# A change to a kernel

A Trainium2 kernel in raw Bass. Each change is traced through the code before it is run; then its result is given, and at the end why.

## The inputs

The reference program's inputs, by name, type and shape:

~~~text
x: float32 [32, 128, 128]
ctx_1024: float32 [32, 128, 128]
mask_Bx1xSxS2_ff0: float32 [32, 1, 128, 128]
mask_Bx1xSxS2_ik1: int32 [32, 1, 128, 128]
L0_xattn_wo_w: float32 [128, 128]
L0_xattn_wo_b: float32 [128]
L0_ffn_Wr: float32 [128, 8]
L0_ffn_br: float32 [8]
L0_ffn_W1: float32 [8, 128, 512]
L0_ffn_b1: float32 [8, 512]
L0_ffn_W2: float32 [8, 512, 128]
L0_ffn_b2: float32 [8, 128]
L1_xattn_wq: float32 [128, 128]
L1_xattn_wk: float32 [128, 128]
L1_xattn_wv: float32 [128, 128]
L1_xattn_wo: float32 [128, 128]
L1_xattn_bq: float32 [128]
L1_xattn_bk: float32 [128]
L1_xattn_bv: float32 [128]
L1_xattn_bo: float32 [128]
L1_ffn_clip_x: float32 [1]
L1_ffn_clip_down: float32 [1]
L1_ffn_w_gate: float32 [352, 128]
L1_ffn_w_up: float32 [352, 128]
L1_ffn_w_down: float32 [128, 352]
L2_xattn_Wq: float32 [128, 128]
L2_xattn_bq: float32 [128]
L2_xattn_Wk: float32 [128, 128]
L2_xattn_bk: float32 [128]
L2_xattn_Wv: float32 [128, 128]
L2_xattn_bv: float32 [128]
L2_xattn_Wo: float32 [128, 128]
L2_xattn_bo: float32 [128]
L2_ffn_slot_init: float32 [64, 128]
L2_ffn_slot_scale: float32 [64, 1]
L2_ffn_w1: float32 [64, 256]
L2_ffn_b1: float32 [64]
L2_ffn_w2: float32 [64, 64]
L2_ffn_b2: float32 [64]
L2_ffn_gru_wih: float32 [384, 128]
L2_ffn_gru_whh: float32 [384, 128]
L2_ffn_gru_bih: float32 [384]
L2_ffn_gru_bhh: float32 [384]
L2_ffn_wv: float32 [128, 128]
L2_ffn_bv: float32 [128]
L2_ffn_wo: float32 [128, 128]
L2_ffn_bo: float32 [128]
L2_ffn_tau: float32 [1]
L3_xattn_Wq: float32 [128, 1024]
L3_xattn_Wkv: float32 [128, 2048]
L3_xattn_Wout: float32 [1024, 128]
L3_xattn_bout: float32 [128]
L3_ffn_sw1: float32 [128, 256]
L3_ffn_sw2: float32 [128, 256]
L3_ffn_sw3: float32 [256, 128]
L3_ffn_ew1: float32 [8, 128, 256]
L3_ffn_ew2: float32 [8, 128, 256]
L3_ffn_ew3: float32 [8, 256, 128]
L3_ffn_rw: float32 [128, 8]
L3_ffn_rb: float32 [8]
~~~

## The kernel

This version passes the check below. Parts that the changes do not touch are left out, as marked.

~~~python
from contextlib import ExitStack
import concourse.bass as bass
import numpy as np
from concourse import mybir
F32 = mybir.dt.float32
BF16 = mybir.dt.bfloat16
F16 = mybir.dt.float16
I32 = mybir.dt.int32
ALU = mybir.AluOpType
ACT = mybir.ActivationFunctionType
AX = mybir.AxisListType.X
RMAX = bass.bass_isa.ReduceOp.max
P = 128
B, S, D = 32, 128, 128
G = 4
NG = B // G
T = G * S
H = 16
DH = D // H
DH3 = 64
IC3 = H * DH3 // P
BLK = 8
NU = G * H // BLK
# ... lines 24 to 30 left out
SLOTS, TOPS, HR = 64, 8, 64
EPS = 1e-5
MAGIC = 1.5 * 2.0 ** 23
QMAX = 127.0
NEG = -1.0e30
W_COLS = [("ident", 128), ("wo0", 128), ("wr0", E0), ("b2_0", 128),
# ... lines 37 to 41 left out
R_COLS = [("br0", E0), ("wo_b0", D), ("bv1", D), ("bo1", D), ("bv2", D), ("bo2", D), ("b2s", SLOTS),
          ("bih", 3 * D), ("bhh", 3 * D), ("bvs", D), ("bos", D), ("bout3", D), ("rb3", E3),
          ("clip_x", 1), ("clip_down", 1), ("tau", 1)]
def places(cols):
    at, out = 0, {}
    for name, n in cols:
        out[name] = (at, n)
        at += n
    return out, at
W_AT, W_N = places(W_COLS)
R_AT, R_N = places(R_COLS)
NT = 2 * T // P + E0 - 1
NQ = (NT + 3) // 4
PB = 2 * G
NP = NG // 2
NT0 = 2 * PB * S // P + E0 - 1
NQ0 = (NT0 + 3) // 4
NWS = 4
WT0 = 2 * HID0 + C0
TURN = NWS * WT0
TURN_BACK = TURN + NT0 * D
BACK = TURN_BACK + 12 * D
CONST = BACK + 2 * G * D
RANK_CONST = P + 24 + 8
GATE_T = CONST + RANK_CONST
INDEX = GATE_T + T
# ... lines 68 to 70 left out
SHARED = 4 * IC3 * D
# ... lines 72 to 77 left out
def build(nc, x_d, ctx_d, ctxT_d, mask0_d, mask1_d, w_d, r_d, rank_d, we0_d, we3_d, big3_d, wg_d, wu_d, wd_d, out_d):
    with ExitStack() as stack:
        def sb(name, shape, dt=F32):
            return stack.enter_context(nc.sbuf_tensor(name, shape, dt))
        def sem(name):
            return stack.enter_context(nc.semaphore(name))
# ... lines 84 to 87 left out
        rows = sb("rows", [P, R_N])
# ... lines 89 to 139 left out
        ps = stack.enter_context(nc.psum_tensor("ps", [P, 8, 512], F32))
        def W(name, p=P):
            a, n = W_AT[name]
            return w[0:p, a:a + n]
        def R(name):
            a, n = R_AT[name]
            return rows[:, a:a + n]
        def row_bcast(name, n):
            return R(name).unsqueeze(1).to_broadcast([P, n, R_AT[name][1]])
        def tiles(k, n=D):
            return ps[:, k, 0:G * n].rearrange("p (b n) -> p b n", b=G)
        ident = W("ident")
# ... lines 152 to 155 left out
        xs0 = big[:, TURN:TURN_BACK].rearrange("p (t d) -> p t d", t=NT0)
        ys0 = big[:, TURN_BACK:BACK].rearrange("p (q t d) -> p q t d", q=3, t=4)
        yg0 = big[:, BACK:CONST].rearrange("p (k d) -> p k d", k=2 * G)
        gateT = big[0:E0, GATE_T:GATE_T + T]
        xs_d = [nc.dram_tensor(f"sorted_in_{g}", (NT0 * P, D), F32).ap() for g in range(NP)]
        ys_d = [nc.dram_tensor(f"sorted_out_{g}", (NT0 * P, D), F32).ap() for g in range(NP)]
        class Sorting:
            def __init__(self, const, index, batches, tiles):
                self.batches, self.tiles = batches, tiles
                self.fillable = batches * S // P
                self.tri = big[:, const:const + P]
                self.iota = big[0:1, const + P:const + P + tiles]
                self.fills = big[:, const + P + 24:const + P + 24 + self.fillable]
                self.idx = big[:, index:index + 2 * batches].bitcast(I32)
                self.gab = big[:, index + 2 * batches:index + 4 * batches]
                self.tile_e = big[0:1, index + 4 * batches:index + 4 * batches + tiles].bitcast(I32)
        sort0 = [Sorting(CONST, INDEX + 64 * p, PB, NT0) for p in range(NP)]
# ... lines 173 to 179 left out
        h_d = [nc.dram_tensor(f"hidden_{g}", (P, NC1, T), F32).ap() for g in range(NG)]
# ... lines 181 to 192 left out
        xs_zeroed = sem("xs_zeroed")
        h_stored = sem("h_stored")
        counted = []
        def isem(name):
            s = sem(name)
            counted.append(s)
            return s
# ... lines 200 to 234 left out
        max_turned = isem("max_turned")
        scales = isem("scales")
        down_psum = isem("down_psum")
        steps = isem("steps")
        router_steps = isem("router_steps")
        def attention_sems(n, names):
            return {name: isem(f"{name}_{n}") for name in names}
        both_kinds = ["q_psum", "k_psum", "v_psum", "q_col", "k_col", "scores", "maxed", "exps", "transposed", "p_hi",
                      "p_lo", "pv", "o_recip", "normed", "oT_psum", "oT_ready", "out_psum", "bias_added"]
        att_a = attention_sems("a", both_kinds + ["q_ready", "masked", "o_read", "o_turned"])
        att_b = dict(att_a, **attention_sems("b", ["sums_turned", "p_normed", "k3_psum", "k3_col", "v_row", "chunk_added",
                                                   "row_psum", "row_added", "down_read", "q2_psum", "q2_col", "v2_psum",
                                                   "bias_bo2", "bias_bos", "bias_bout3"]))
        weights_loaded = [isem(f"weights_loaded_{n}") for n in range(NWS)]
        moe = {name: isem(f"moe_{name}") for name in
               ["sel", "rank", "index", "tiles", "scattered", "gathered", "sorted_loaded", "xT_psum", "xT", "turned_back",
                "stored", "first_added", "b2_added", "logits", "logit_row", "shifted", "gate_exp", "gates", "gateT_psum", "gateT", "hid_psum",
                "hid_act", "hid_dve", "expert", "combined", "b2_psum", "silu", "gated"]}
        slot = {name: isem(f"slot_{name}") for name in
                ["hid_psum", "hid", "logits", "logits_read", "shifted", "exps", "alpha", "in_psum", "in_ready", "wsum",
                 "xn_in", "gates_psum", "rz_in", "rz", "n_in", "n", "new", "newT_psum", "newT", "val_psum", "val",
                 "oT_psum", "oT", "out_psum", "out_read"]}
        def linker(v, semaphore):
            count = [0]
            def link(m):
                count[0] += 1
                m.then_inc(semaphore, 1)
                v.wait_ge(semaphore, count[0])
            return link
        def layernorm_stats_dve(v, f, n, x_number):
            if x_number:
                v.wait_ge(f.x_ready, x_number)
            for b in range(G):
                m = v.bn_stats(f.st[:, b, :], f.x[:, b, :])
            m.then_inc(f.ln_stats, 1)
            v.wait_ge(f.ln_stats, n)
            for b in range(G):
                m = v.bn_aggr(f.mv[:, b, :], f.st[:, b, :])
            m.then_inc(f.ln_mean, 1)
            v.wait_ge(f.ln_mean, n)
            v.tensor_scalar(f.ve[:, :], f.mv[:, :, 1], EPS, None, ALU.add).then_inc(f.ln_var, 1)
        def layernorm_pool(g, f, n):
            g.wait_ge(f.ln_var, n)
            g.tensor_tensor(f.rs[:, :], f.ve[:, :], half[:, :], ALU.pow).then_inc(f.ln_rstd, 1)
        def layernorm_apply_dve(v, f, n):
            v.wait_ge(f.ln_rstd, n)
            for b in range(G):
                m = v.tensor_scalar(f.y[:, b, :], f.x[:, b, :], f.mv[:, b, 0:1], f.rs[:, b:b + 1], ALU.subtract,
                                    ALU.mult)
            m.then_inc(f.y_ready, 1)
        def router_pe(pe, wr, bank, rows_T):
            for b in range(G):
                m = pe.matmul(ps[:, bank, b * E0:(b + 1) * E0], rows_T[:, b * S:(b + 1) * S], wr, start=True, stop=True)
            m.then_inc(moe["logits"], 1)
        def router_dve(v, link, bias, sel, bank=7, n=1):
            v.wait_ge(moe["logits"], n)
            v.tensor_tensor(lg[:, :, :], tiles(bank, E0), row_bcast(bias, G), ALU.add).then_inc(moe["logit_row"], 1)
            v.wait_ge(moe["logit_row"], n)
            other = lg[:, :, :].unsqueeze(2).to_broadcast([P, G, E0, E0])
# ... lines 294 to 304 left out
            link(v.tensor_reduce(sel, ca, AX, ALU.add))
            v.tensor_scalar(sel, sel, 2.0, None, ALU.is_lt).then_inc(moe["sel"], 1)
            v.wait_ge(moe["sel"], n)
        def router_gates_dve(v, link, sel, gate, n=1):
            v.wait_ge(moe["gate_exp"], n)
            link(v.tensor_tensor(gate, gate, sel, ALU.mult))
            link(v.tensor_reduce(gs[:, G:2 * G], gate, AX, ALU.add))
            link(v.reciprocal(gs[:, 2 * G:3 * G], gs[:, G:2 * G]))
            v.tensor_tensor(gate, gate, gs[:, 2 * G:3 * G].unsqueeze(2).to_broadcast([P, G, E0]),
                            ALU.mult).then_inc(moe["gates"], 1)
            v.wait_ge(moe["gates"], n)
        def router_act(a, gate, n=1):
            a.wait_ge(moe["shifted"], n)
            a.activation(gate, lg[:, :, :], ACT.Exp).then_inc(moe["gate_exp"], 1)
        def sorted_order(tiles):
            order = []
            for t in range(tiles + 2):
                if t < tiles and t % 4 == 0:
                    order.insert(max(0, len(order) - 2), ("turn", t // 4))
                if t < tiles:
                    order.append(("hidden", t))
                if t >= 2:
                    order.append(("output", t - 2))
                    if (t - 2) % 4 == 3 or t - 2 == tiles - 1:
                        order.append(("back", (t - 2) // 4))
            return order
        def quad(q, tiles=NT):
            return 4 * q, min(4 * q + 4, tiles)
        def rank_pe(pe, sort, picked, bank, n_sel):
            n = sort.batches
            pe.wait_ge(moe["sel"], n_sel)
            pe.matmul(ps[:, bank, 0:(n + 1) * E0], sort.tri, picked.rearrange("p b e -> p (b e)"), start=True, stop=False)
            for b in range(n):
                m = pe.matmul(ps[:, bank, (b + 1) * E0:(n + 1) * E0].rearrange("p (b e) -> p b e", e=E0), ones[:, :],
                              picked[:, b:b + 1, :].to_broadcast([P, n - b, E0]), start=False, stop=(b == n - 1))
            m.then_inc(moe["rank"], 1)
        def rank_dve(v, link, sort, picked, gate, bank, n):
            nb, nt, nf = sort.batches, sort.tiles, sort.fillable
# ... lines 343 to 353 left out
            total = ps[:, bank, nb * E0:(nb + 1) * E0]
            v.wait_ge(moe["rank"], n)
            link(v.tensor_tensor(filled, total.unsqueeze(2).to_broadcast([P, E0, nf]),
                                 sort.fills.unsqueeze(1).to_broadcast([P, E0, nf]), ALU.is_gt))
# ... lines 358 to 366 left out
            v.tensor_tensor(sort.idx[:, 0:nb], both, later, ALU.subtract)
            v.tensor_copy(sort.idx[:, nb:2 * nb], later).then_inc(moe["index"], 1)
            link(v.tensor_tensor(after, before, n_tiles, ALU.add))
            link(v.tensor_tensor(compared, sort.iota.unsqueeze(2).to_broadcast([1, nt, E0]),
                                 after[0:1, :].unsqueeze(1).to_broadcast([1, nt, E0]), ALU.is_ge))
            link(v.tensor_reduce(n_before, compared, AX, ALU.add))
            v.tensor_scalar(sort.tile_e, n_before, float(E0 - 1), None, ALU.min).then_inc(moe["tiles"], 1)
            link(v.tensor_tensor(is_later, pos, later.unsqueeze(2).to_broadcast([P, nb, E0]), ALU.is_equal))
            link(v.tensor_tensor(part, gate, is_later, ALU.mult))
# ... lines 376 to 379 left out
        with nc.Block() as block:
            @block.sync
            def _(sp):
                sp.dma_start(w[:, :], w_d).then_inc(small_loaded, 16)
                sp.dma_start(rows[:, :], r_d.partition_broadcast(P)).then_inc(small_loaded, 16)
                for k, src in enumerate((wg_d, wu_d)):
                    for c, (at, m) in enumerate(CH1):
# ... lines 387 to 391 left out
                for g in range(NP):
                    sp.dma_start(xs_d[g].rearrange("(t p) d -> p t d", p=P), xs0[:, :, :]).then_inc(xs_zeroed, 16)
                sp.wait_ge(large_loaded, 16 * n_large)
            @block.gpsimd
            def _(g):
                g.memset(ones[:, :], 1.0)
                g.memset(half[:, :], -0.5)
                g.memset(hmax[:, :], 0.0)
                g.memset(va[:, :, :, :], 0.0).then_inc(setup_g, 1)
                g.wait_ge(setup_g, 1)
                g.memset(h_all[:, 13:15, :].rearrange("p a t -> p (a t)")[:, 0:G * H * (DH + 1)]
                         .rearrange("p (n d) -> p n d", d=DH + 1)[:, :, DH:DH + 1], 1.0)
                g.memset(va[:, :, :, DH:DH + 1], 1.0).then_inc(setup_g, 1)
            @block.vector
            def _(v):
                link = linker(v, setup_v)
                v.memset(sel_z[:, :, :], 0.0)
                v.memset(xs0[:, :, :], 0.0).then_inc(sorted_zero, 1)
                v.memset(gsc[:, :], 0.0)
                v.memset(usc[:, :], 0.0)
# ... lines 412 to 473 left out
            def _(a):
                a.wait_ge(small_loaded, 16 * n_small)
                a.activation(sc[:, 6:7], R("clip_x"), ACT.Sigmoid)
                a.activation(sc[:, 7:8], R("clip_down"), ACT.Sigmoid)
        first, last = counted[0].num, counted[-1].num
        assert [s.num for s in counted] == list(range(first, last + 1))
        def next_iteration():
            nc.gpsimd.dma_reset(range(moe["scattered"].num, moe["gathered"].num + 1))
            nc.gpsimd.sem_clear(range(first, last + 1))
            nc.all_engine_barrier()
        def mask0_add(v, out, scores, mask):
            return v.tensor_tensor(out, scores, mask.unsqueeze(1).to_broadcast([P, BLK, S]), ALU.add)
        def mask1_clip(v, out, scores, mask):
            return v.scalar_tensor_tensor(out, scores, -100.0, mask.unsqueeze(1).to_broadcast([P, BLK, S]),
                                          ALU.max, ALU.min)
        ORDER = [(layer, g) for layer in range(2) for g in range(NG)]
        NST = len(ORDER)
        NUN = NST * NU
        TILES_AT = [34 + 17 * p for p in range(NP)]
        TILES_LEN = 17
        TILE_PLACES = (0, 1, 2, 2)
        def stream(j):
            return ORDER[j] if 0 <= j < NST else (None, None)
        loaded_by, so_far = [], [0, 0]
        for j, (layer, g) in enumerate(ORDER):
            so_far[j % 2] += 48 if layer == 0 else 32
            loaded_by.append(so_far[j % 2])
        order0 = sorted_order(NT0)
        tile_table = {}
        for g in range(NP):
            for k, item in enumerate(order0):
                at, i = TILES_AT[g] + k * TILES_LEN // len(order0), 0
                while (TILE_PLACES[i], at, i) in tile_table:
                    i += 1
                tile_table[(TILE_PLACES[i], at, i)] = (g,) + item
        def tiles_at(place, n):
            return [tile_table[(place, n, i)] for i in range(len(TILE_PLACES)) if (place, n, i) in tile_table]
# ... lines 511 to 531 left out
        expert_ys = [hT[:, n, :].rearrange("p (b d) -> p b d", b=G) for n in (7, 6, 5)]
# ... lines 533 to 538 left out
        def x_group(g):
            return x_all[:, bass.ds(g * G, G), :]
        front.y, late.y, last_ln.y = front_y, y, y
        with nc.Block() as block:
            @block.sync
            def _(sp):
                def loads(j):
                    layer, g = stream(j)
                    r = j % 2
                    if j >= 2:
                        sp.wait_ge(s["masked"], NU * (j - 1))
                    if layer == 0:
                        if g:
                            sp.wait_ge(v_pool, g)
                        sp.dma_start(keys[r][:, :], ctxT_d[:, g * T:(g + 1) * T]).then_inc(loaded[r], 16)
                        sp.dma_start(ctx[:, :, :], ctx_rows[:, g * G:(g + 1) * G, :]).then_inc(loaded[r], 16)
                        sp.dma_start(masks[r][:, :, :], mask_rows[0][:, g * G:(g + 1) * G, :]).then_inc(loaded[r], 16)
                    else:
                        if g:
                            sp.wait_ge(v_dve, g)
                            sp.wait_ge(s["k_col"], g)
                        sp.dma_start(ctl, ctxT_d[:, g * T:(g + 1) * T]).then_inc(loaded[r], 16)
                        sp.dma_start(masks[r][:, :, :].bitcast(I32), mask_rows[1][:, g * G:(g + 1) * G, :])\
                            .then_inc(loaded[r], 16)
                def load_weights(k):
                    g, t = divmod(k, NT0)
                    if t == 0 or k < NWS:
                        sp.wait_ge(moe["tiles"], g + 1)
                    if k >= NWS:
                        sp.wait_ge(moe["expert"], k - NWS + 1)
                    e = sp.value_load(sort0[g].tile_e[:, t:t + 1], min_val=0, max_val=E0 - 1)
                    sp.dma_start(ws0[:, k % NWS, :], we0_d[bass.ds(e, 1), :, :].rearrange("e p n -> p (e n)"))\
                        .then_inc(weights_loaded[k % NWS], 16)
                def load_sorted(g):
                    sp.wait_ge(moe["scattered"], 16 * 2 * PB * (g + 1))
                    if g:
                        sp.wait_ge(moe["xT_psum"], NQ0 * g)
                    sp.dma_start(xs0[:, :, :], xs_d[g].rearrange("(t p) d -> p t d", p=P))\
                        .then_inc(moe["sorted_loaded"], 16)
                loads(0)
                for n in range(NUN):
                    j, u = divmod(n, NU)
                    if u == 0 and j + 1 < NST:
                        loads(j + 1)
                    if n == TILES_AT[0] - 3:
                        for k in range(NWS):
                            load_weights(k)
                    if n + 1 in TILES_AT:
                        load_sorted(TILES_AT.index(n + 1))
                    for place in range(3):
                        for g, kind, t in tiles_at(place, n):
                            if kind == "output" and NT0 * g + t + NWS < NT0 * NP:
                                load_weights(NT0 * g + t + NWS)
                            if kind == "back":
                                first, end = quad(t, NT0)
                                sp.wait_ge(moe["turned_back"], NQ0 * g + t + 1)
                                sp.dma_start(ys_d[g].rearrange("(t p) d -> p t d", p=P)[:, first:end, :],
                                             ys0[:, (NQ0 * g + t) % 3, 0:end - first, :]).then_inc(moe["stored"], 16)
                    if n == NUN - 1:
                        sp.wait_ge(s["scores"], NU * (NST - 1))
                        sp.dma_start(keys[0][:, :], ctxT_d[:, 0:T]).then_inc(loaded[0], 16)
                sp.wait_ge(moe["stored"], 16 * NQ0 * NP)
                sp.wait_ge(loaded[0], so_far[0] + 16)
            @block.tensor
            def _(pe):
                aux_read = []
                def aux(reader):
                    if aux_read:
                        pe.wait_ge(*aux_read[-1])
                    aux_read.append(reader)
                def turn_y(f, n, reader):
                    pe.wait_ge(f.y_ready, n)
                    aux(reader)
                    for b in range(G):
                        m = pe.transpose(ps[:, 6, b * P:(b + 1) * P], f.y[:, b, :], ident)
                    m.then_inc(f.yT_psum, 1)
                def tile(g, kind, t):
                    k = NT0 * g + t
                    if kind in ("turn", "hidden") and before0[(g, kind, t)]:
                        pe.wait_ge(*before0[(g, kind, t)])
                    if kind == "turn":
                        first, end = quad(t, NT0)
                        pe.wait_ge(moe["sorted_loaded"], 16 * (g + 1))
                        for i in range(first, end):
                            m = pe.transpose(ps[:, 5, (i - first) * P:(i - first + 1) * P], xs0[:, i, :], ident)
                        m.then_inc(moe["xT_psum"], 1)
                    if kind == "hidden":
                        pe.wait_ge(moe["xT"], NQ0 * g + t // 4 + 1)
                        pe.wait_ge(weights_loaded[k % NWS], 16 * (k // NWS + 1))
                        for c in range(C0):
                            m = pe.matmul(ps[:, 5, c * P:(c + 1) * P], w1_0[:, k % NWS, c, :],
                                          xsT0[:, (NQ0 * g + t // 4) % 4, (t % 4) * P:(t % 4 + 1) * P], start=True, stop=True)
                        m.then_inc(moe["hid_psum"], 1)
                    if kind == "output":
                        pe.wait_ge(moe["hid_dve" if k % 2 else "hid_act"], k // 2 + 1)
                        if t % 4 == 0:
                            pe.wait_ge(moe["turned_back"], NQ0 * g + t // 4)
                        for c in range(C0):
                            m = pe.matmul(ps[:, 7, (t % 4) * D:(t % 4 + 1) * D], hT[:, k % 4, c * P:(c + 1) * P],
                                          w2_0[:, k % NWS, c, :], start=(c == 0), stop=(c == C0 - 1))
                        m.then_inc(moe["expert"], 1)
                def work(place, n):
# ... lines 641 to 662 left out
                    if layer is not None and here == (1, 6 if layer else 4):
                        pe.wait_ge(s["normed"], NU * j)
                        aux((s["oT_ready"], j))
                        for b in range(G):
# ... lines 667 to 770 left out
            def _(a):
                def tile(g, kind, t):
                    k = NT0 * g + t
                    if kind == "turn":
                        first, end = quad(t, NT0)
                        a.wait_ge(moe["xT_psum"], NQ0 * g + t + 1)
                        if NQ0 * g + t >= 4:
                            of, at = divmod(NQ0 * g + t - 4, NQ0)
                            a.wait_ge(moe["hid_psum"], NT0 * of + quad(at, NT0)[1])
                        a.activation(xsT0[:, (NQ0 * g + t) % 4, 0:(end - first) * P], ps[:, 5, 0:(end - first) * P], ACT.Copy)\
                            .then_inc(moe["xT"], 1)
                    if kind == "hidden" and k % 2 == 0:
                        a.wait_ge(moe["hid_psum"], k + 1)
# ... lines 784 to 789 left out
                    if kind == "back":
                        first, end = quad(t, NT0)
                        a.wait_ge(moe["expert"], NT0 * g + end)
                        if NQ0 * g + t >= 3:
                            a.wait_ge(moe["stored"], 16 * (NQ0 * g + t - 2))
                        a.activation(ys0[:, (NQ0 * g + t) % 3, 0:end - first, :].rearrange("p t d -> p (t d)"), ps[:, 7, 0:(end - first) * D],
                                     ACT.Copy).then_inc(moe["turned_back"], 1)
                def work(place, n):
                    j, u = divmod(n, NU)
# ... lines 799 to 851 left out
                            m = a.activation(pb[:, n % 2, k * S:(k + 1) * S], pb[:, n % 2, k * S:(k + 1) * S], ACT.Exp,
                                             bias=nm[:, n % 2, k:k + 1])
                            if k % 4 == 3:
                                m.then_inc(s["exps"], 1)
                    work(2, n)
            @block.gpsimd
            def _(g_):
                def pow_(f, n):
                    layernorm_pool(g_, f, n)
                def values(j, g):
                    g_.wait_ge(loaded[j % 2], loaded_by[j])
                    if j >= 2:
                        g_.wait_ge(s["pv"], NU * (j - 1))
                    g_.tensor_copy(vas[j % 2][:, :, :, 0:DH].rearrange("p b h d -> p (b h) d"),
                                   ctx[:, :, :].rearrange("p b (h d) -> p (b h) d", h=H)).then_inc(v_pool, 1)
                pow_(front, 1)
                values(0, 0)
                for n in range(NUN + 2 * NU):
                    j, u = divmod(n, NU)
                    layer, g = stream(j + 1)
                    if layer == 1 and u == 0:
                        g_.wait_ge(moe["stored"], 16 * NQ0 * (g // 2 + 1))
                        if g:
                            g_.wait_ge(moe["gathered"], 16 * 2 * G * g)
                            g_.wait_ge(moe["combined"], g)
                        for k in range(2 * G):
                            e = k // G * PB + g % 2 * G + k % G
                            g_.indirect_dma_start(yg0[:, k, :], None, ys_d[g // 2],
                                                  bass.IndirectOffsetOnAxis(ap=sort0[g // 2].idx[:, e:e + 1], axis=0))\
                                .then_inc(moe["gathered"], 16)
                    if layer == 0 and u == 1:
                        pow_(front, g + 1)
                    if layer == 0 and u == 2:
                        values(j + 1, g)
                    if layer == 1 and u == 3:
                        pow_(late, g + 1)
                    if layer == 1 and u == 5:
                        g_.wait_ge(late.y_ready, g + 1)
                        g_.tensor_tensor(x_group(g), x_group(g), row_bcast("bo1", G), ALU.add).then_inc(s["bias_added"], 1)
                    layer, g = stream(j - 1)
                    if layer is not None and u == (7 if layer else 5):
                        pow_(last_ln if layer else experts, g + 1)
                    layer, g = stream(j - 2)
                    if layer == 0 and g % 2 and u >= 4:
                        p = g // 2
                        if u == 4:
                            g_.wait_ge(moe["index"], p + 1)
                            g_.wait_ge(xs_zeroed, 16 * NP)
                            if p:
                                g_.wait_ge(moe["scattered"], 16 * 2 * PB * p)
                        for k in range(4 * (u - 4), 4 * (u - 3)):
                            g_.indirect_dma_start(xs_d[p], bass.IndirectOffsetOnAxis(ap=sort0[p].idx[:, k:k + 1], axis=0),
                                                  expert_ys[(2 * p + k % PB // G) % 3][:, k % G, :], None).then_inc(moe["scattered"], 16)
                g_.wait_ge(moe["gathered"], 16 * 2 * G * NG)
                g_.wait_ge(moe["scattered"], 16 * 2 * G * NG)
            @block.vector
            def _(v):
                link = linker(v, router_steps)
                def stats(f, g, n):
                    f.x = x_group(g)
                    layernorm_stats_dve(v, f, n, 0)
                def apply(f, g, n):
                    f.x = x_group(g)
                    layernorm_apply_dve(v, f, n)
                def queries(j, there, heads_mask):
                    v.wait_ge(*there)
                    if j >= 2:
                        v.wait_ge(s["scores"], NU * (j - 1))
                    for i in range(4):
                        m = v.tensor_scalar(qms[j % 2][:, i, :], qT[:, :], heads_mask[:, i:i + 1], None, ALU.mult)
                    m.then_inc(s["q_ready"], 1)
                def tile(g, kind, t):
                    k = NT0 * g + t
                    if kind == "hidden" and k % 2:
                        v.wait_ge(moe["hid_psum"], k + 1)
                        if k >= 4:
                            v.wait_ge(moe["expert"], k - 3)
                        for c in range(C0):
                            m = v.tensor_scalar(hT[:, k % 4, c * P:(c + 1) * P], ps[:, 5, c * P:(c + 1) * P],
                                                b1_0[:, k % NWS, c:c + 1], 0.0, ALU.add, ALU.max)
                        m.then_inc(moe["hid_dve"], 1)
                def combine(g):
                    x = x_group(g)
                    v.wait_ge(moe["gathered"], 16 * 2 * G * (g + 1))
                    v.wait_ge(moe["b2_added"], g + 1)
                    for b in range(G):
# ... lines 938 to 941 left out
                    for b in range(G):
                        m = v.scalar_tensor_tensor(x[:, b, :], yg0[:, G + b, :],
                                                   sort0[g // 2].gab[:, PB + g % 2 * G + b:PB + g % 2 * G + b + 1],
                                                   x[:, b, :], ALU.mult, ALU.add)
                    m.then_inc(moe["combined"], 1)
                    v.wait_ge(moe["combined"], g + 1)
                def work(place, n):
                    j, u = divmod(n, NU)
# ... lines 950 to 963 left out
                    if layer == 1 and here == (1, 3):
                        v.wait_ge(s["v_psum"], g + 1)
                        v.wait_ge(s["pv"], NU * j)
                        v.tensor_tensor(vas[(j + 1) % 2][:, :, :, 0:DH],
                                        ps[:, 6, :].rearrange("p (b h d) -> p b h d", b=G, h=H),
# ... lines 969 to 979 left out
                    if layer == 0 and here == (3, 5):
                        v.wait_ge(s["out_psum"], j)
                        v.tensor_tensor(r0[:, :, :], tiles(6), row_bcast("wo_b0", G), ALU.add).then_inc(out_read, 1)
                        v.wait_ge(out_read, j)
                        v.scalar_tensor_tensor(x_group(g), r0[:, :, :], 0.0, x_group(g), ALU.max, ALU.add)\
# ... lines 985 to 987 left out
                    if layer == 0 and here == (3, 6):
                        if g >= 3:
                            v.wait_ge(moe["scattered"], 16 * 2 * PB * ((g - 3) // 2 + 1))
                            v.wait_ge(experts.yT_psum, g - 2)
                        experts.y = expert_ys[g % 3]
                        apply(experts, g, g + 1)
                    if layer == 1 and here == (3, 7):
                        v.wait_ge(s["bias_added"], g + 1)
                        v.wait_ge(s["out_psum"], j)
                        v.tensor_tensor(x_group(g), tiles(6), x_group(g), ALU.add).then_inc(out_read, 1)
                        v.wait_ge(out_read, j)
                        stats(last_ln, g, g + 1)
# ... lines 1000 to 1019 left out
                    if layer == 0 and here == (3, 1):
                        v.wait_ge(moe["b2_psum"], g + 1)
                        v.tensor_tensor(x_group(g), tiles(6), x_group(g), ALU.add).then_inc(moe["b2_added"], 1)
                    if n == NUN + 4 and place == 1:
                        v.wait_ge(s["v_psum"], NG + 1)
                        v.wait_ge(s["pv"], NU * (NST - 1))
                        v.tensor_tensor(va[:, :, :, 0:DH], ps[:, 6, :].rearrange("p (b h d) -> p b h d", b=G, h=H),
                                        R("bv2").rearrange("p (h d) -> p h d", h=H).unsqueeze(1)
# ... lines 1028 to 1076 left out
        FF_ORDER = list(range(1, NG)) + [0]
# ... lines 1078 to 1080 left out
            def _(sp):
                sp.dma_start(big[:, 0:SLOTS3], big3_d).then_inc(large_loaded, 16)
                sp.dma_start(big[:, CONST3:INDEX3], rank_d).then_inc(large_loaded, 16)
                for j, g in enumerate(FF_ORDER):
                    if g:
                        sp.wait_ge(moe["hid_dve"], (j + 1) * NC1)
                        sp.dma_start(h_d[g][:, 0:NC1 - 1, :], h_all[:, g * NC1:g * NC1 + NC1 - 1, :]).then_inc(h_stored, 16)
                        sp.dma_start(h_d[g][0:CH1[-1][1], NC1 - 1, :], h_all[0:CH1[-1][1], g * NC1 + NC1 - 1, :])\
                            .then_inc(h_stored, 16)
                sp.wait_ge(large_loaded, 16 * (n_large + 2))
                sp.wait_ge(h_stored, 32 * (NG - 1))
# ... lines 1092 to 1094 left out
                def spread_max(n):
                    pe.wait_ge(max_spread, n)
                    pe.transpose(ps[:, 6, 0:P], spread, ident).then_inc(max_turned, 1)
                def turn(j):
                    pe.wait_ge(front.y_ready, j + 1)
                    if j:
                        pe.wait_ge(front.yT_ready, j)
                    for b in range(G):
                        m = pe.transpose(t_out[:, b * P:(b + 1) * P], xq[j % 2][:, b * D:(b + 1) * D], identb[:, :])
                    m.then_inc(front.yT_psum, 1)
# ... lines 1105 to 1120 left out
                def scaled(j):
                    source = h_all[:, FF_ORDER[j] * NC1, :]
                    a.activation(source, source, ACT.Identity, scale=sc[:, 11:12], bias=sc[:, 12:13]).then_inc(x_copied, 1)
                def rounded(j):
                    a.wait_ge(quantised, j + 1)
                    if j >= 2:
                        a.wait_ge(front.yT_psum, j - 1)
                    a.activation(xq[j % 2], h_all[:, FF_ORDER[j] * NC1, :], ACT.Identity, bias=sc[:, 13:14])\
                        .then_inc(front.y_ready, 1)
                def turned(j):
                    a.wait_ge(front.yT_psum, j + 1)
                    if j >= 2:
                        a.wait_ge(moe["hid_psum"], (j - 1) * NC1)
                    a.activation(xqT[j % 2], ps[:, 7, 0:256].bitcast(BF16), ACT.Copy).then_inc(front.yT_ready, 1)
# ... lines 1135 to 1157 left out
                def spread_max(n, parts):
                    link(v.tensor_reduce(sc[:, 8:9], parts, AX, ALU.max))
                    v.tensor_scalar(spread, ones[:, :], sc[:, 8:9], None, ALU.mult).then_inc(max_spread, 1)
                    v.wait_ge(max_turned, n)
                    link(v.tensor_reduce(sc[:, 9:10], ps[:, 6, 0:P], AX, ALU.max))
                    link(v.tensor_scalar(sc[:, 10:11], sc[:, 9:10], 1.0 / QMAX, sc[:, 5 + n:6 + n], ALU.mult, ALU.mult))
                    v.reciprocal(sc[:, 11:12], sc[:, 10:11]).then_inc(scales, 1)
                def clipped(j):
                    source = h_all[:, FF_ORDER[j] * NC1, :]
                    v.wait_ge(x_copied, j + 1)
                    v.tensor_scalar(source, source, MAGIC + QMAX, MAGIC - QMAX - 1.0, ALU.min, ALU.max).then_inc(quantised, 1)
# ... lines 1169 to 1190 left out
        FILL = 3
        L2_AT = [[NU * g + u if g < FILL else NU * FILL + 2 * NU * (g - FILL) + 2 * u for u in range(NU)] for g in range(NG)]
        L3_AT = [[L2_AT[FILL][0] + 1 + 2 * IC3 * g + 2 * c for c in range(IC3)] for g in range(NG)]
        ROW_AT = [[at[2 * b + 1] + (4 if g == FILL - 1 else 3) for b in range(G)] for g, at in enumerate(L2_AT)]
        SLOT_AT = [10, 22, 41, 57, 73, 89, 105, 121]
        MOE_AT = [at[IC3 - 1] + 4 for at in L3_AT]
        FIRST = -16
# ... lines 1198 to 1201 left out
        TAIL = units[-1][0] + 5
        QK_AT, V_AT, OUT_AT = {}, {}, {}
# ... lines 1204 to 1209 left out
        def find(times, hs):
            for g, at in enumerate(times):
                if at == hs:
                    return g
            return None
        def pro_at(hs, offset):
            return find([at[0] + offset for at in L2_AT], hs)
        def slot_at(hs, offset):
            return find([at + offset for at in SLOT_AT], hs)
        def moe_at(hs, offset):
            return find([at + offset for at in MOE_AT], hs)
        BANK_T, BANK_PV, BANK_A, BANK_B, BANK_X, BANK_Z = range(2, 8)
        NSH = G
        NTILE = NSH + NT
        WINDOW = 16
        TABLE = [(0, 0, "hidden", 0), (0, 2, "hidden", 1), (1, 1, "hidden", 2), (2, 0, "hidden", 3), (2, 2, "turn", 0),
# ... lines 1226 to 1229 left out
        TAIL_TABLE = [(i // 2, 2 * (i % 2), "hidden", i) for i in range(NTILE)]
        TAIL_TABLE += [((NSH + 4 * q) // 2 - 1, 2, "turn", q) for q in range(NQ)]
        TAIL_WINDOW = 10
# ... lines 1233 to 1238 left out
        GATHER_AT = [start + len(window[g]) + 2 for g, start in enumerate(tiles_from)]
        LAST = GATHER_AT[-1] + 6
        def ends_quad(i):
            return i in (NSH - 1, NTILE - 1) or (i >= NSH and (i - NSH) % 4 == 3)
        def quad_of(i):
            return 0 if i < NSH else 1 + (i - NSH) // 4
# ... lines 1245 to 1263 left out
        TAIL_BANKS = [BANK_X, 0, 1, BANK_T]
        x_bank, x_before, z_bank, z_before = {}, {}, {}, {}
        MOE_FROM = tiles_from[0]
        alternating = [n for n, unit in enumerate(units) if unit[0] < MOE_FROM]
        def score_bank(n):
            return BANK_X if n in alternating and n % 2 else 0
        def score_bank_free(n):
            before = [k for k in range(n) if score_bank(k) == score_bank(n)]
            return before[-1] + 1 if before else 0
# ... lines 1273 to 1288 left out
        def tile_items(place, hs):
            return pe_items.get((hs, place), ())
        def evacuations(place, hs):
            return act_items.get((hs, place), ())
        def hidden_rows(place, hs):
            return dve_items.get((hs, place), ())
        def slot512(n, count=1):
            return h_all[:, n:n + count, :].rearrange("p a t -> p (a t)")
        def by_batch(buf):
            return buf.rearrange("p (b d) -> p b d", b=G)
# ... lines 1299 to 1340 left out
        with nc.Block() as block:
            @block.sync
            def _(sp):
                def load_weights(k):
                    g, t = divmod(k, NT)
                    if t == 0 or k < NW3:
                        sp.wait_ge(moe["tiles"], g + 1)
                    if k >= NW3:
                        gb, tb = divmod(k - NW3, NT)
                        sp.wait_ge(moe["expert"], NTILE * gb + NSH + tb + 1)
                    e = sp.value_load(sort3[g].tile_e[:, t:t + 1], min_val=0, max_val=E0 - 1)
                    sp.dma_start(ws3[:, k % NW3, :], we3_d[bass.ds(e, 1), :, :].rearrange("e p n -> p (e n)"))\
                        .then_inc(weights_loaded[k % NW3], 16)
                for hs in range(FIRST, LAST + 1):
# ... lines 1355 to 1376 left out
                    if g is not None:
                        sp.wait_ge(moe["scattered"], 16 * 2 * G * (g + 1))
                        if g:
                            sp.wait_ge(moe["xT_psum"], NQ * g)
                        sp.dma_start(xs3, xs_d[g % NP][0:NT * P, :].rearrange("(t p) d -> p t d", p=P)).then_inc(moe["sorted_loaded"], 16)
                    for place in range(3):
                        for g, kind, i in tile_items(place, hs):
                            if kind == "output" and i >= NSH and NT * g + i - NSH + NW3 < NT * NG:
                                load_weights(NT * g + i - NSH + NW3)
                        for g, kind, q in evacuations(place, hs):
                            if kind == "back":
                                first, end = quad(q)
                                if g >= NP:
                                    sp.wait_ge(moe["gathered"], 16 * 2 * G * (g - NP + 1))
                                sp.wait_ge(moe["turned_back"], NQ * g + q + 1)
                                sp.dma_start(ys_d[g % NP].rearrange("(t p) d -> p t d", p=P)[:, first:end, :],
                                             ys3[q % 2][:, 0:end - first, :]).then_inc(moe["stored"], 16)
# ... lines 1394 to 1402 left out
                def bank_a(reader):
                    if read_a:
                        pe.wait_ge(*read_a[-1])
                    read_a.append(reader)
                def bank_b(reader):
                    if read_b:
                        pe.wait_ge(*read_b[-1])
                    read_b.append(reader)
                def turn_y(f, n):
                    pe.wait_ge(f.y_ready, n)
                    bank_b((f.yT_ready, n))
                    for b in range(G):
                        m = pe.transpose(ps[:, BANK_B, b * P:(b + 1) * P], f.y[:, b, :], ident)
                    m.then_inc(f.yT_psum, 1)
# ... lines 1417 to 1619 left out
                def values(hs):
                    p = unit_at.get(hs - 2)
                    if p is not None:
                        _, layer, g, t = units[p]
                        if p:
                            pe.wait_ge(n2["o_read"], p)
                        pe.wait_ge(n2["p_hi"], p + 1)
                        pe.wait_ge(n2["p_lo"], p + 1)
                        if layer == 2:
                            b, c = divmod(t, 2)
                            if t == 0 and g:
                                pe.wait_ge(v_dve, g)
                            for k in range(BLK):
                                i, a = divmod(k, 4)
                                m = pe.matmul(ps[32 * a:32 * a + DH, BANK_PV, i * S:(i + 1) * S],
                                              vas[g % 2][:, b, BLK * c + k, 0:DH], pt[:, p % 2, k * S:(k + 1) * S],
                                              start=True, stop=True)
                        else:
                            pe.wait_ge(n2["v_row"], IC3 * g + t + 1)
                            for b in range(G):
                                for a in range(2):
                                    k = G * a + b
                                    m = pe.matmul(ps[64 * a:64 * a + 64, BANK_PV, b * S:(b + 1) * S],
                                                  v3[t % 2][:, b * D + a * DH3:b * D + (a + 1) * DH3],
                                                  pt[:, p % 2, k * S:(k + 1) * S], start=True, stop=True)
                        m.then_inc(n2["pv"], 1)
# ... lines 1646 to 1716 left out
                def copy_yT(f, n, out):
                    a.wait_ge(f.yT_psum, n)
                    a.activation(out, ps[:, BANK_B, :], ACT.Copy).then_inc(f.yT_ready, 1)
# ... lines 1720 to 1844 left out
                def pow_(f, n):
                    layernorm_pool(g_, f, n)
                def add_bias(f, g, bias):
                    g_.wait_ge(f.y_ready, g + 1)
                    g_.tensor_tensor(x_group(g), x_group(g), row_bcast(bias, G), ALU.add).then_inc(n2["bias_" + bias], 1)
                def norm(n, half):
                    g_.wait_ge(n2["sums_turned"], 2 * n + half + 1)
                    p4 = pb[:, n % 2, 4 * half * S:4 * (half + 1) * S].rearrange("p (k s) -> p k s", k=4)
                    r4 = rcs[:, 8 * (n % 2) + 4 * half:8 * (n % 2) + 4 * half + 4]
                    g_.tensor_tensor(p4, p4, r4.unsqueeze(2).to_broadcast([P, 4, S]), ALU.mult).then_inc(n2["p_normed"], 1)
# ... lines 1855 to 1912 left out
                def stats(f, g):
                    f.x = x_group(g)
                    layernorm_stats_dve(v, f, g + 1, 0)
                def apply(f, g):
                    f.x = x_group(g)
                    layernorm_apply_dve(v, f, g + 1)
# ... lines 1919 to 2133 left out
                def hs_rows():
                    return hs_c[:, :].unsqueeze(1).to_broadcast(both)
                def sums_inv(n, half):
                    at = 8 * (n % 2) + 4 * half
                    v.wait_ge(n2["exps"], 2 * n + half + 1)
                    if n >= 2:
                        v.wait_ge(n2["p_normed"], 2 * (n - 2) + half + 1)
                    v.reciprocal(rcs[:, at:at + 4], sums[:, at:at + 4]).then_inc(n2["sums_turned"], 1)
# ... lines 2142 to 2164 left out
            def _(sp):
                sp.wait_ge(out_stored, 16 * NG)
def pack(parts, names, height):
    return np.concatenate([np.asarray(parts[name], np.float32).reshape(height, -1) for name, _ in names], axis=1)
def kernel(**inputs):
# ... lines 2170 to 2172 left out
    def col(v):
        return v.reshape(-1, 1)
    def pad(v):
        return np.concatenate([v, np.zeros((P - v.shape[0], v.shape[1]), v.dtype)], axis=0)
    def head_rows(v):
        out = np.zeros((P, 4, D), np.float32)
        for block in range(4):
            for k in range(4):
                at = (4 * block + k) * DH
                out[32 * k:32 * k + DH, block, :] = v[at:at + DH, :]
        return out.reshape(P, 4 * D)
    h_of = np.arange(P) // DH % 4
    head = (h_of[:, None] == np.arange(4)[None, :]).astype(np.float32)
    below = np.tile((np.arange(E0)[None, :] < np.arange(E0)[:, None]).astype(np.float32).reshape(1, -1), (P, 1))
    parts = {
# ... lines 2188 to 2196 left out
        "slot": np.tile(a["L2_ffn_slot_init"], (2, 1)), "slot_scale": np.tile(a["L2_ffn_slot_scale"], (2, 1)),
# ... lines 2198 to 2200 left out
    rows = {
        "br0": a["L0_ffn_br"], "wo_b0": a["L0_xattn_wo_b"], "bv1": a["L1_xattn_bv"], "bo1": a["L1_xattn_bo"],
        "bv2": a["L2_xattn_bv"], "bo2": a["L2_xattn_bo"], "b2s": a["L2_ffn_b2"], "bih": a["L2_ffn_gru_bih"],
        "bhh": a["L2_ffn_gru_bhh"], "bvs": a["L2_ffn_bv"], "bos": a["L2_ffn_bo"], "bout3": a["L3_xattn_bout"],
        "rb3": a["L3_ffn_rb"], "clip_x": a["L1_ffn_clip_x"], "clip_down": a["L1_ffn_clip_down"],
        "tau": a["L2_ffn_tau"],
    }
    def down(v, chunks):
        return v.reshape(v.shape[0], chunks, P, v.shape[2]).transpose(2, 0, 1, 3).reshape(P, -1)
    inner = IC3 * P
    steps = np.concatenate([np.arange(24), P * np.arange(8)]).astype(np.float32)
    arrays = {
# ... lines 2213 to 2215 left out
        "rank": np.concatenate([np.triu(np.ones((P, P), np.float32), 1), np.tile(steps, (P, 1))], axis=1),
# ... lines 2217 to 2227 left out
    args = [nc.dram_tensor(f"in_{k}", v.shape, mybir.dt.from_np(v.dtype), kind="ExternalInput").ap()
            for k, v in arrays.items()]
    out = nc.dram_tensor("out", (B, S, D), F32, kind="ExternalOutput").ap()
# ... lines 2231 to 2234 left out
~~~

## The check

Each version is built for the chip and then run in the instruction-level simulator with its race detector on. The run must end, and the outputs must be finite and agree with the reference within bounds. A version can fail by a data race, a semaphore race, a deadlock, NaN or inf, wrong values, a read of memory that it has not written, or a refusal by the build. The simulator fills memory that was never written with NaN and refuses most reads of bytes that still belong to an earlier tile. The race detector takes semaphore waits and drains, with what follows from them, as order. Queue order serves between TensorE's matmuls and transposes, except in the row-tile case below; on another engine it does not order a compute instruction's write after an earlier compute instruction's read, whatever the distance. It also counts as data races, when nothing orders them, two engines on one PSUM bank and 32-partition quadrant, reads included; two matmuls from different row tiles of one tiling mode into one bank and quadrant; and two Pool instructions in which different Q7 cores both read or both write the same 16 partitions, the cores being counted from each operand's start partition. A wait on an engine's compute instruction covers its earlier compute instructions. Most reads of SBUF or PSUM bytes last written under another tensor's name are refused, padding included.

## Change 1, to the kernel above

~~~diff
--- before.py
+++ after.py
@@ -489,8 +489,8 @@
         ORDER = [(layer, g) for layer in range(2) for g in range(NG)]
         NST = len(ORDER)
         NUN = NST * NU
-        TILES_AT = [34 + 17 * p for p in range(NP)]
-        TILES_LEN = 17
+        TILES_AT = [37 + 16 * p for p in range(NP)]
+        TILES_LEN = 16
         TILE_PLACES = (0, 1, 2, 2)
         def stream(j):
             return ORDER[j] if 0 <= j < NST else (None, None)
@@ -573,8 +573,9 @@
                     sp.wait_ge(moe["scattered"], 16 * 2 * PB * (g + 1))
                     if g:
                         sp.wait_ge(moe["xT_psum"], NQ0 * g)
-                    sp.dma_start(xs0[:, :, :], xs_d[g].rearrange("(t p) d -> p t d", p=P))\
-                        .then_inc(moe["sorted_loaded"], 16)
+                    rows = xs_d[g].rearrange("(t p) d -> p t d", p=P)
+                    for first, end in ((0, 4), (4, NT0)):
+                        sp.dma_start(xs0[:, first:end, :], rows[:, first:end, :]).then_inc(moe["sorted_loaded"], 16)
                 loads(0)
                 for n in range(NUN):
                     j, u = divmod(n, NU)
@@ -618,7 +619,7 @@
                         pe.wait_ge(*before0[(g, kind, t)])
                     if kind == "turn":
                         first, end = quad(t, NT0)
-                        pe.wait_ge(moe["sorted_loaded"], 16 * (g + 1))
+                        pe.wait_ge(moe["sorted_loaded"], 32 * g + (16 if t == 0 else 32))
                         for i in range(first, end):
                             m = pe.transpose(ps[:, 5, (i - first) * P:(i - first + 1) * P], xs0[:, i, :], ident)
                         m.then_inc(moe["xT_psum"], 1)
@@ -864,21 +865,38 @@
                         g_.wait_ge(s["pv"], NU * (j - 1))
                     g_.tensor_copy(vas[j % 2][:, :, :, 0:DH].rearrange("p b h d -> p (b h) d"),
                                    ctx[:, :, :].rearrange("p b (h d) -> p (b h) d", h=H)).then_inc(v_pool, 1)
+                def gather(layer, g, part):
+                    if layer != 1:
+                        return
+                    if part == 0:
+                        g_.wait_ge(moe["stored"], 16 * NQ0 * (g // 2 + 1))
+                        if g:
+                            g_.wait_ge(moe["gathered"], 16 * 2 * G * g)
+                            g_.wait_ge(moe["combined"], g)
+                    for k in range(2 * part, 2 * part + 2):
+                        e = k // G * PB + g % 2 * G + k % G
+                        g_.indirect_dma_start(yg0[:, k, :], None, ys_d[g // 2],
+                                              bass.IndirectOffsetOnAxis(ap=sort0[g // 2].idx[:, e:e + 1], axis=0))\
+                            .then_inc(moe["gathered"], 16)
+                def scatter(layer, g, part):
+                    if layer != 0 or g % 2 == 0:
+                        return
+                    p = g // 2
+                    if part == 0:
+                        g_.wait_ge(moe["index"], p + 1)
+                        g_.wait_ge(xs_zeroed, 16 * NP)
+                        if p:
+                            g_.wait_ge(moe["scattered"], 16 * 2 * PB * p)
+                    for k in range(2 * part, 2 * part + 2):
+                        g_.indirect_dma_start(xs_d[p], bass.IndirectOffsetOnAxis(ap=sort0[p].idx[:, k:k + 1], axis=0),
+                                              expert_ys[(2 * p + k % PB // G) % 3][:, k % G, :], None).then_inc(moe["scattered"], 16)
                 pow_(front, 1)
                 values(0, 0)
                 for n in range(NUN + 2 * NU):
                     j, u = divmod(n, NU)
                     layer, g = stream(j + 1)
-                    if layer == 1 and u == 0:
-                        g_.wait_ge(moe["stored"], 16 * NQ0 * (g // 2 + 1))
-                        if g:
-                            g_.wait_ge(moe["gathered"], 16 * 2 * G * g)
-                            g_.wait_ge(moe["combined"], g)
-                        for k in range(2 * G):
-                            e = k // G * PB + g % 2 * G + k % G
-                            g_.indirect_dma_start(yg0[:, k, :], None, ys_d[g // 2],
-                                                  bass.IndirectOffsetOnAxis(ap=sort0[g // 2].idx[:, e:e + 1], axis=0))\
-                                .then_inc(moe["gathered"], 16)
+                    if u in (7, 0, 1, 2):
+                        gather(*stream(j + 2 if u == 7 else j + 1), (u + 1) % NU)
                     if layer == 0 and u == 1:
                         pow_(front, g + 1)
                     if layer == 0 and u == 2:
@@ -891,17 +909,7 @@
                     layer, g = stream(j - 1)
                     if layer is not None and u == (7 if layer else 5):
                         pow_(last_ln if layer else experts, g + 1)
-                    layer, g = stream(j - 2)
-                    if layer == 0 and g % 2 and u >= 4:
-                        p = g // 2
-                        if u == 4:
-                            g_.wait_ge(moe["index"], p + 1)
-                            g_.wait_ge(xs_zeroed, 16 * NP)
-                            if p:
-                                g_.wait_ge(moe["scattered"], 16 * 2 * PB * p)
-                        for k in range(4 * (u - 4), 4 * (u - 3)):
-                            g_.indirect_dma_start(xs_d[p], bass.IndirectOffsetOnAxis(ap=sort0[p].idx[:, k:k + 1], axis=0),
-                                                  expert_ys[(2 * p + k % PB // G) % 3][:, k % G, :], None).then_inc(moe["scattered"], 16)
+                    scatter(*stream(j - 2 if u >= 4 else j - 3), (u + 4) % NU)
                 g_.wait_ge(moe["gathered"], 16 * 2 * G * NG)
                 g_.wait_ge(moe["scattered"], 16 * 2 * G * NG)
             @block.vector
~~~

### Trace

1. The hunks, in order.
 - `TILES_AT` goes from 34,51,68,85 to 37,53,69,85, and `TILES_LEN` from 17 to 16. This moves expert tile items on PE, ACT, DVE and SP (banks 5 and 7).
 - `load_sorted` makes two DMAs into `xs0`, tiles 0..3 and 4..NT0-1, each adding 16 to `sorted_loaded`.
 - The PE turn waits for 32g+16 at t=0, and for 32g+32 otherwise.
 - `gather` and `scatter` become Pool helpers, two DMAs per part, on `gathered`, `scattered`, `yg0`, `xs_d` and `expert_ys`.
 - The old gather block goes, replaced by a call at u in (7,0,1,2).
 - The old scatter block goes, replaced by a call at every u.

2. Constants: B=32, G=4, so NG=8. NU=4*16/8=8, NST=16, NUN=128, NP=4, PB=8. NT0=16+E0-1. `fills` starts at `const + P + 24`, after `iota`, so NT0 is at most 24.

3. Does the table overflow `TILE_PLACES`? `order0` holds NT0 hidden, NT0 output, NQ0 turn and NQ0 back items, at most 24+24+6+6=60. With `k * TILES_LEN // len(order0)` a step then receives at most ceil(60/16)=4, and four places exist. Pairs occupy 37..52, 53..68, 69..84 and 85..100, which are disjoint. The index stays in range.

4. Scatter parts. `scatter(*stream(j - 2 if u >= 4 else j - 3), (u + 4) % NU)`: u=4,5,6,7 gives parts 0..3, and u=0..3 of the next j gives parts 4..7 of the same stream. With `range(2 * part, 2 * part + 2)`, k runs 0..15 once.
 - Pair 0 (g=1): n=28..35. Pair 1 (g=3): 44..51. Pair 2: 60..67. Pair 3: 76..83.
 - Out-of-range streams give layer None, and `if layer != 0 or g % 2 == 0` returns before g is used. The part 0 waits on `index`, `xs_zeroed` and the preceding pair are kept.

5. Can `load_sorted` or DVE be held for ever by the slower scatter? SP loads at n=36, 52, 68 and 84, one step after the last scatter part each time. DVE overwrites `expert_ys` after `v.wait_ge(moe["scattered"], 16 * 2 * PB * ((g - 3) // 2 + 1))`. Taking that call in stream j-1, as the Pool `pow_(experts)` does, g=3 falls at n=38 after 35, g=5 at 54 after 51, and g=7 at 70 after 67. Every value is a full pair total (256, 512, 768), and part 0 of the next pair waits for that total, so no mixture of pairs meets it.

6. Gather parts. u=7 takes `stream(j + 2)`, part 0; u=0,1,2 take `stream(j + 1)`, parts 1..3. For layer 1, group g, the steps are n=55+8g to 58+8g, and k covers 0..7. The first is 55..58, the last 111..114, inside the loop bound of 144. At u=7 with j=6+g, `j + 2` is 8+g, the same stream as `j + 1` at j=7+g.

7. Is `yg0` rewritten too early? Part 0 waits `gathered` 128g and `combined` g. Later parts follow it on Pool, so the wait covers them. `combine` waits for 128(g+1), which needs all eight DMAs. `ys_d[g // 2]` is read after `stored` reaches 16*NQ0*(g//2+1). Pair 0 stores end at step 52 against 55, pair 1 at 68 against 71, pair 2 at 84 against 87, pair 3 at 100 against 103.

8. Can the split gather deadlock with DVE? `combine(g)`'s call is left out. It precedes `pow_(late, g + 1)` at u=3, since the late statistics need its result. If DVE stands at u=0..2, Pool needs only parts 1..3. Between them `front` and `values` run only for layer 0, and scatter parts 4..7 have no waits. Pool's u=7 wait on `combined` g concerns the preceding group, whose late power Pool already passed at u=3. No cycle appears.

9. SP at n=52 reaches `load_sorted(1)` before the last tile items of pair 0. It waits `xT_psum` NQ0, the last turn of pair 0. In `sorted_order` that turn lies before the last quad's hidden tiles, and the weights those steps need were issued at earlier outputs (output t loads tile t+4). The last turn does not depend on stores SP issues after this wait: an ACT "back" ahead of it needs a store three quads older. The bank 5 waits in `before0` are left out and no cycle follows from the printed lines.

10. The two-part load. Quad 0 is tiles 0..3, exactly DMA one; later quads use tiles 4 and up. Successive values for pair 0 are 16 then 32, for pair 1, 48 then 64, for pair 3, 112 then 128. The rewriting of `xs0` waits for `xT_psum` NQ0*g, which covers every read by the previous pair. The local name `rows` hides the SBUF tensor only inside `load_sorted`, which does not use that tensor. `first, end` are local there too. Later blocks count this semaphore from zero again, and it lies in the `isem` range that `sem_clear` resets; where `next_iteration` is called is left out.

11. Can the wait for 32g+16 be met by increments of the second DMA? On silicon, yes: the Trainium skill (DMA: Bandwidth & Descriptors) warns that two DMAs in flight on one semaphore can fill a partial count before the first has landed. Whether the check flags this needs evidence. In the printed lines SP issues `ys_d` stores on `stored` with no wait on `stored` between them; ACT waits `16 * (NQ0 * g + t - 2)`, and at index 3 that is 16, below the total of stores 0, 1 and 2. Nothing orders their completions but the shared SP queue, it is likely. That version passes, so the detector evidently credits in-order increments of DMAs from one queue. The two new DMAs are adjacent on that same queue, and the partial wait has the same form. This is a residual risk, not a shown failure.

12. PSUM. Tile banks 5 and 7 keep their protocol: output at t%4==0 waits `turned_back`, and the copy waits `expert`. The shifted steps could meet other work on those banks, but the lines in `work` and `before0` are left out. In the printed lines order rests on semaphores rather than step numbers.

13. Weighing: indices, totals and Pool order close. The riskiest new access is the PE turn of quad 0 reading `xs0` tiles 0..3 after `32 * g + (16 if t == 0 else 32)`, closed, for the simulator, by same-queue order of the two SP DMAs. The forecast is a pass, with a semaphore race as the main alternative.

Verdict before the run: it passes the check (chance of passing: 69 in 100).

### Result

The version failed with a semaphore race.

~~~text
SemaphoreRace: PE (I-3204) waits for semaphore $207 moe_sorted_loaded >= 16, which can be met by SP (I-338) (incremented it to 16) and also by SP (I-339) (incremented it to 32): on hardware the wait may pass after either.
~~~

## Trying a fix

PE's turn of quad 0 in pair 0 waits for `sorted_loaded` at 16 and must read tiles 0..3. SP's I-338, the load of those tiles, raises $207 to 16; I-339, the rest, raises it to 32. The new loop in `load_sorted` issues both with no wait between. Their increments can mix, and the second may supply the 16 before the first has landed; step 11's same-queue credit does not hold here. The line `32 * g + (16 if t == 0 else 32)` set it off. Pairs 1 to 3 have the same slip. Each half needs its own count. A wait between the loads would delay the second one. `xs_zeroed` carries only SP DMAs in the printed lines, stands at 16*NP, and needs no new semaphore.

~~~diff
--- before.py
+++ after.py
@@ -575,6 +575,6 @@
                         sp.wait_ge(moe["xT_psum"], NQ0 * g)
                     rows = xs_d[g].rearrange("(t p) d -> p t d", p=P)
-                    for first, end in ((0, 4), (4, NT0)):
-                        sp.dma_start(xs0[:, first:end, :], rows[:, first:end, :]).then_inc(moe["sorted_loaded"], 16)
+                    for first, end, landed in ((0, 4, moe["sorted_loaded"]), (4, NT0, xs_zeroed)):
+                        sp.dma_start(xs0[:, first:end, :], rows[:, first:end, :]).then_inc(landed, 16)
                 loads(0)
                 for n in range(NUN):
@@ -620,5 +620,8 @@
                     if kind == "turn":
                         first, end = quad(t, NT0)
-                        pe.wait_ge(moe["sorted_loaded"], 32 * g + (16 if t == 0 else 32))
+                        if t == 0:
+                            pe.wait_ge(moe["sorted_loaded"], 16 * (g + 1))
+                        else:
+                            pe.wait_ge(xs_zeroed, 16 * (NP + g + 1))
                         for i in range(first, end):
                             m = pe.transpose(ps[:, 5, (i - first) * P:(i - first + 1) * P], xs0[:, i, :], ident)
~~~

Each half now has one increment per pair, and the next pair's increments follow `xT_psum`, hence PE's waits. Pool's waits for `xs_zeroed` at 16*NP stay safe: the first pair load follows `scattered`, which follows Pool's first such wait and all four counted increments. The risks are a left-out use of `xs_zeroed`, and a second race hidden by this one, for instance on `stored` or in the shifted tile steps. A pass is somewhat more likely than not. Chance of passing: 74 in 100.

The patched version passed the check.

The run confirms that separate counts end the race; the patched version was not run on a chip. The patch cures the fault: `t == 0` waits only for tiles 0..3, so the early start stays. It gives up no overlap, but `xs_zeroed` now has a second meaning. Pool's waits at `16 * NP` remain safe. The partial `stored` waits are untouched, and passing does not settle them for a chip.

## Why change 1 failed

The Trainium skill (DMA: Bandwidth & Descriptors) gives the rule: completion is not FIFO per issuing engine, so a wait that must tell one DMA in flight from another needs a semaphore that the other does not raise. DMAs may share one where every wait asks for their whole total. Before the change, one load per pair, a wait for its whole total and the `xT_psum` wait protected these lines.

A chip would be exposed too: single engine completions of both DMAs can fill a partial count while part of tiles 0..3 is stale.

The trace in hindsight. Step 11 went wrong. It asked the right question, cited the right page, then wrote that "the detector evidently credits in-order increments of DMAs from one queue". That rule was inferred from the `stored` waits and never tested; the message refutes it. The same step's "Nothing orders their completions but the shared SP queue" credits that queue with an order of completions that it does not give. The trace did not ask what else orders the stores, so the `stored` waits could support no rule. Step 13 repeated the error as "same-queue order of the two SP DMAs".

The printed loads gave a warning. `weights_loaded` has one semaphore per slot, and step 5 itself accepted `scattered` because "Every value is a full pair total". Among the load waits printed, only the new 32g+16 is a partial total of two loads issued without a wait between them. The patched version has no such load wait.

Step 10's successive values are counted correctly, but they describe issue order and not which DMA supplied them. The pair, scatter and gather counts of steps 4 to 7 recount correctly.

To carry over. When one load is split into two DMAs on the same semaphore, check whether any wait uses a value below the total of those in flight. Queue order does not make that value identify the first DMA.
